# A change to a kernel

A Trainium2 kernel in raw Bass. Each change is traced through the code before it is run; then its result is given, and at the end why.

## The inputs

From the reference program:

~~~python
kernel_name = 'mk_vit_tower_postln_d1_tok_img1024_r4_8a078d'
~~~

The reference program's inputs, by name, type and shape:

~~~text
x: float32 [16, 3, 96, 96]
L0_tok_W: float32 [768, 256]
L0_attn_ln1_g: float32 [256]
L0_attn_ln1_b: float32 [256]
L0_attn_Wqkv: float32 [256, 768]
L0_attn_bqkv: float32 [768]
L0_attn_Wo: float32 [256, 256]
L0_attn_bo: float32 [256]
L0_attn_ln2_g: float32 [256]
L0_attn_ln2_b: float32 [256]
L0_attn_W1: float32 [256, 1024]
L0_attn_b1: float32 [1024]
L0_attn_W2: float32 [1024, 256]
L0_attn_b2: float32 [256]
L0_ffn_W1: float32 [8, 256, 1024]
L0_ffn_b1: float32 [8, 1024]
L0_ffn_W2: float32 [8, 1024, 256]
L0_ffn_b2: float32 [8, 256]
L0_ffn_Wr: float32 [256, 8]
L0_ffn_br: float32 [8]
~~~

## The kernel

This version passes the check below. Parts that the changes do not touch are left out, as marked.

~~~python
from contextlib import ExitStack
import numpy as np
import concourse.bass as bass
from concourse.bass import ds
from concourse import mybir
ALU = mybir.AluOpType
ACT = mybir.ActivationFunctionType
F32 = mybir.dt.float32
BF16 = mybir.dt.bfloat16
I32 = mybir.dt.int32
AX = mybir.AxisListType.X
P = 128
IMGS, SEQ, D, H, HD = 16, 36, 256, 16, 16
TOK = IMGS * SEQ
KT = D // P
TILES = [(t, min(P, TOK - t)) for t in range(0, TOK, P)]
NT = len(TILES)
PATCH_K = 3 * 16 * 16 // P
F = 1024
FT = F // P
E = 8
PAIRS = IMGS // 2
HG = 3
GROUPS = [(o, min(HG, H - o)) for o in range(0, H, HG)]
VW = HD + 1
CH = P
NCH = (TOK - E) // CH + E
EXP_W = KT * F + FT * D
EB_W = F + D
ROW_W = D + 2
EPS = 1e-5
NEG = -1e30
def const_layout():
    at, out = 0, {}
    for name, w in (("ident", P), ("headmask", 4), ("cos", NT * HD), ("sin", NT * HD), ("before", P), ("ones", P),
                    ("vmask", H * VW), ("causal", 8 * SEQ), ("id64", 64), ("valid", NT), ("tokno", NT), ("thr", E * NT),
                    ("upto", E * E), ("chunkno", NCH * E), ("eidx", E)):
        out[name] = (at, at + w)
        at += w
    return out, at
def shape_constants():
    lay, width = const_layout()
    c = np.zeros((P, width), np.float32)
    p = np.arange(P)
    def put(name, a):
        lo, hi = lay[name]
        c[:, lo:hi] = np.broadcast_to(a, (P,) + a.shape[1:]).reshape(P, hi - lo)
    put("ident", np.eye(P))
    put("headmask", ((p[:, None] % 64) // HD == np.arange(4)[None, :]).astype(np.float32))
    inv = 1.0 / 10000.0 ** (np.arange(0, HD, 2, dtype=np.float32) / np.float32(HD))
    pos = ((p[:, None] + P * np.arange(NT)[None, :]) % SEQ).astype(np.float32)
    ang = pos[:, :, None] * np.concatenate([inv, inv]).astype(np.float32)[None, None, :]
    sign = np.where(np.arange(HD) < HD // 2, -1.0, 1.0)
    put("cos", np.cos(ang))
    put("sin", np.sin(ang) * sign)
    put("before", (p[:, None] < p[None, :]).astype(np.float32))
    put("ones", np.ones((P, P)))
    vm = (p[:, None] // SEQ == np.arange(H)[None, :] % HG).astype(np.float32)
    put("vmask", np.repeat(vm, VW, axis=1))
    q = p % 64
    ca = np.where((q[:, None] < SEQ) & (np.arange(SEQ)[None, :] > q[:, None]), NEG, 0.0)
    put("causal", np.tile(ca, (1, 8)))
    put("id64", (q[:, None] == np.arange(64)[None, :]).astype(np.float32))
    put("valid", (p[:, None] + P * np.arange(NT)[None, :] < TOK).astype(np.float32))
    put("tokno", p[:, None] + P * np.arange(NT)[None, :] + 1.0)
    put("thr", np.tile(CH * np.arange(NT), E)[None, :])
    put("upto", (np.arange(E)[None, :] <= np.arange(E)[:, None]).astype(np.float32).reshape(1, -1))
    put("chunkno", np.repeat(np.arange(NCH), E)[None, :])
    put("eidx", np.arange(E)[None, :])
    return c
def tower(nc, xT_d, tokw_d, wqkv_d, wo_d, w1_d, w2_d, we_d, wr_d, rows_d, cols_d, eb_d, const_d, out_d):
    ctx = ExitStack()
    with ctx:
        def sb(name, shape, dt=F32):
            return ctx.enter_context(nc.sbuf_tensor(name, shape, dt))
        def sem(name):
            return ctx.enter_context(nc.semaphore(name))
        lay, cw = const_layout()
        const = sb("const", [P, cw])
        def cst(name):
            return const[:, lay[name][0]:lay[name][1]]
        ident = cst("ident")
        xs_dram = nc.dram_tensor("chunk_rows", [NCH * CH, ROW_W], F32, kind="Internal").ap()
        eb_dram = nc.dram_tensor("expert_bias_parts", [3, E * EB_W], BF16, kind="Internal").ap()
        v_dram = nc.dram_tensor("v_scratch", [TOK, D], F32, kind="Internal").ap()
        RES = 3
        we = sb("expert_w", [P, E * EXP_W])
        early = we[:, RES * EXP_W:E * EXP_W]
        at = [0]
        def carve(n):
            at[0] += n
            assert at[0] <= (E - RES) * EXP_W
            return early[:, at[0] - n:at[0]]
        vb = carve(IMGS * H * VW).rearrange("p (i o c) -> p i o c", i=IMGS, o=H)
        vrep = carve(IMGS * D).rearrange("p (i c) -> p i c", i=IMGS)
        tokw = carve(PATCH_K * D).rearrange("p (k n) -> p k n", k=PATCH_K)
        wqkv = carve(KT * 3 * D).rearrange("p (k n) -> p k n", k=KT)
        at[0] = 3 * EXP_W
        km_f = carve(KT * 4 * TOK)
        km = km_f.rearrange("p (t h n) -> p t h n", t=KT, h=4)
        xT = km_f[:, 0:PATCH_K * TOK].rearrange("p (k n) -> p k n", k=PATCH_K)
        hidT = km_f[:, 0:FT * TOK].rearrange("p (k n) -> p k n", k=FT)
        wo = sb("wo", [P, KT, D])
        w1 = carve(KT * F).rearrange("p (k n) -> p k n", k=KT)
        w2 = sb("w2", [P, FT, D])
        wr = sb("wr", [P, KT, E])
        rows = sb("rows", [P, 5 * D + E])
        cols = sb("cols", [P, 4 * KT + FT])
        res = sb("res", [P, NT, D])
        mid = sb("mid", [P, NT, D])
        pay = sb("pay", [P, NT, ROW_W])
        x2 = carve(NT * D).rearrange("p (i c) -> p i c", i=NT)
        nT = sb("nT", [P, KT, TOK])
        oT = nT
# ... lines 115 to 117 left out
        XE_END = ROW_W + D + 2 * F
        scr = sb("scr", [P, XE_END + E * EB_W // 2])
        nrm = [x2, scr[:, 0:NT * D].rearrange("p (i c) -> p i c", i=NT), pay]
        qk = scr[:, 0:1024].rearrange("p (b n) -> p b n", b=2)
        ropec = scr[:, 1024:2048].rearrange("p (b n) -> p b n", b=2)
        ropes = scr[:, 2048:3072].rearrange("p (b n) -> p b n", b=2)
        vt = scr[:, 3072:3584].rearrange("p (b n) -> p b n", b=2)
        QTW = TOK + 32
        qT = scr[:, 3584:3584 + KT * QTW].rearrange("p (t n) -> p t n", t=KT)
        dif = scr[:, 0:1152].rearrange("p (b n) -> p b n", b=2)
        prob = scr[:, 1152:2304].rearrange("p (b n) -> p b n", b=2)
        pT = scr[:, 4800:4800 + 1536].rearrange("p (b g n) -> p b g n", b=2, g=len(GROUPS))
        on = scr[:, 6336:6848].rearrange("p (b n) -> p b n", b=2)
        xe = scr[:, 0:ROW_W]
        xeT = scr[:, ROW_W:ROW_W + D].rearrange("p (k n) -> p k n", k=KT)
        eg = scr[:, ROW_W + D:ROW_W + D + F]
        egT = scr[:, ROW_W + D + F:XE_END].rearrange("p (k n) -> p k n", k=FT)
        ez = res[:, 0, :]
        eout = res[:, 1, :]
        xk = mid[:, :, :].rearrange("p i c -> p (i c)")
        ebr = scr[0:3, XE_END:XE_END + E * EB_W // 2].bitcast(BF16)
        zero = pay[:, 0, :]
        est = sb("est", [P, 16])
        eti = sb("eti", [P, 1], I32)
        EBP = E * EB_W // P
# ... lines 143 to 153 left out
        tmp = sb("tmp", [P, NCH * E])
        meta = sb("meta", [P, NCH + 1])
        metai = sb("metai", [P, NCH + 1], I32)
        row = sb("row", [P, NT])
        rowi = sb("rowi", [P, NT], I32)
        mx = sb("mx", [P, 2, H])
        rinv = sb("rinv", [P, 2, H])
        caus = sb("caus", [P, 8 * SEQ], BF16)
        id64 = sb("id64b", [P, 64], BF16)
        bank = [ctx.enter_context(nc.psum_tensor(f"bank{b}", [P, 512], F32)) for b in range(4)]
        bank45 = ctx.enter_context(nc.psum_tensor("bank45", [P, 1024], F32))
        bank += [bank45[:, 0:512], bank45[:, 512:1024]]
        bank += [ctx.enter_context(nc.psum_tensor(f"bank{b}", [P, 512], F32)) for b in (6, 7)]
        xt_in = [sem(f"xt_in{k}") for k in range(PATCH_K)]
        const_in = sem("const_in")
        rows_in = sem("rows_in")
        wqkv_in = sem("wqkv_in")
        mlp_in = sem("mlp_in")
        vt_out = [sem(f"vt_out{i}") for i in range(NT)]
        vrep_in = sem("vrep_in")
        out_st = sem("out_st")
        tok_mm = sem("tok_mm")
        res_ready = sem("res_ready")
        dve = sem("dve")
        pl = sem("pl")
        nrm_ready = [sem(f"nrm_ready{l}") for l in range(3)]
        nT_mm = [sem(f"nT_mm{l}") for l in range(3)]
# ... lines 181 to 193 left out
        vb_ready = sem("vb_ready")
# ... lines 195 to 200 left out
        on_ready = sem("on_ready")
        oT_mm = sem("oT_mm")
        oT_ready = sem("oT_ready")
# ... lines 204 to 211 left out
        we_in = [sem(f"we_in{e}") for e in range(E)]
# ... lines 213 to 242 left out
        def inverse_root(eng, link, vh, y, a, b, var):
            link(eng.tensor_scalar(vh, var, EPS, -0.5, ALU.add, ALU.mult))
            link(eng.tensor_scalar(y.bitcast(I32), vh.bitcast(I32), -0.5, float(0x5F3759DF - 0x40400000),
                                   ALU.mult, ALU.add))
            for _ in range(3):
                if y.shape[1] == 1:
                    link(eng.scalar_tensor_tensor(out=b, in0=y, scalar=y, in1=vh, op0=ALU.mult, op1=ALU.mult))
                else:
                    link(eng.tensor_tensor(a, y, y, ALU.mult))
                    link(eng.tensor_tensor(b, a, vh, ALU.mult))
                link(eng.scalar_tensor_tensor(out=y, in0=b, scalar=1.5, in1=y, op0=ALU.add, op1=ALU.mult))
        def chunks_in_use(eng):
            eng.wait_ge(meta_ready, 2)
            return eng.value_load(metai[0:1, NCH:NCH + 1], min_val=1, max_val=NCH)
        @block.sync
        def _(sp):
# ... lines 259 to 262 left out
            sp.dma_start(cols[:, :], cols_d).then_inc(const_in, 16)
            sp.dma_start(rows[:, :], rows_d.broadcast_to((P, 5 * D + E))).then_inc(rows_in, 16)
            sp.dma_start(wqkv[:, :, :], wqkv_d).then_inc(wqkv_in, 16)
            sp.dma_start(wo[:, :, :], wo_d).then_inc(mlp_in, 16)
            sp.dma_start(w1[:, :, :], w1_d).then_inc(mlp_in, 16)
            sp.dma_start(w2[:, :, :], w2_d).then_inc(mlp_in, 16)
            sp.dma_start(wr[:, :, :], wr_d).then_inc(mlp_in, 16)
            sp.dma_start(ebf[:, 0, :], eb_d).then_inc(eb_in, 16)
            sp.wait_ge(zero_ready, 1)
            sp.dma_start(xs_dram.rearrange("(c p) d -> p c d", p=CH),
                         zero.rearrange("p (o d) -> p o d", o=1).broadcast_to((P, NCH, ROW_W)))\
                .then_inc(rows_cleared, 16)
            for e in range(RES):
                sp.dma_start(we[:, e * EXP_W:(e + 1) * EXP_W], we_d[e]).then_inc(we_in[e], 16)
            for i, (t0, n) in enumerate(TILES):
                sp.wait_ge(vt_ready, i + 1)
                sp.dma_start(v_dram[t0:t0 + n, :], vt[0:n, i % 2, :]).then_inc(vt_out[i], 16)
            for i in range(NT):
                sp.wait_ge(vt_out[i], 16)
            for j in range(HG):
                sp.dma_start(vrep[SEQ * j:SEQ * (j + 1), :, :],
                             v_dram.rearrange("(i k) c -> k i c", k=SEQ)).then_inc(vrep_in, 16)
            sp.wait_ge(eb_split, 3)
            sp.dma_start(eb_dram.rearrange("s (p c) -> p s c", p=P), ebp[:, :, :]).then_inc(ebp_out, 16)
            sp.wait_ge(av_mm, PAIRS)
            sp.wait_ge(ebp_out, 16)
            for e in range(RES, 6):
                sp.dma_start(we[:, e * EXP_W:(e + 1) * EXP_W], we_d[e]).then_inc(we_in[e], 16)
            sp.wait_ge(oT_ready, PAIRS)
            sp.dma_start(ebr, eb_dram).then_inc(ebr_in, 16)
            sp.wait_ge(down_mm, NT)
            sp.wait_ge(hx_ready, NT)
            for e in range(6, E):
                sp.dma_start(we[:, e * EXP_W:(e + 1) * EXP_W], we_d[e]).then_inc(we_in[e], 16)
            n_chunks = chunks_in_use(sp)
            sp.wait_ge(xs_out, 16 * NT)
# ... lines 299 to 305 left out
        def _(pe):
            def transpose_tile(l, i):
                t0, n = TILES[i]
                b = bank[(1 if l == 2 else 5) + i % 2]
                pe.wait_ge(nrm_ready[l], i + 1)
                if i >= 2:
                    pe.wait_ge(nT_ready[l], i - 1)
                for k in range(KT):
                    last = pe.transpose(b[:, k * P:k * P + n], nrm[l][0:n, i, k * P:(k + 1) * P], ident[0:n, 0:n])
                last.then_inc(nT_mm[l], 1)
# ... lines 316 to 341 left out
            def turn_qk(i):
                t0, n = TILES[i]
                pe.wait_ge(rope_ready, i + 1)
                if i == 0:
                    pe.wait_ge(res_ready, NT)
                else:
                    pe.wait_ge(qT_ready, i)
                    pe.wait_ge(km_ready, i)
                for j in range(4):
                    last = pe.transpose(bank[4 + 3 * (j // 2)][:, (j % 2) * P:(j % 2) * P + n], ropec[0:n, i % 2, j * P:(j + 1) * P],
                                        ident[0:n, 0:n])
                last.then_inc(qkT_mm, 1)
            transpose_tile(0, 0)
# ... lines 355 to 362 left out
            def scores(p):
                if p == 0:
                    pe.wait_ge(qT_ready, NT)
                    pe.wait_ge(km_ready, NT)
                    pe.wait_ge(qpad_ready, 1)
                    pe.wait_ge(mask_ready, 2)
                    pe.wait_ge(vt_ready, NT)
                if p >= 2:
                    pe.wait_ge(dif_ready, p - 1)
                for im in range(2):
                    q0 = (2 * p + im) * SEQ
                    for half in range(2):
                        s = bank[2 * (p % 2) + half][64 * im:64 * im + 64, :]
                        r = slice(64 * half, 64 * half + 64)
                        pe.matmul(s[:, 0:8 * SEQ], id64[r, :], caus[r, :], start=True, stop=False,
                                  skip_group_check=True)
                        for t in range(KT):
                            last = pe.matmul(s[:, t * 4 * SEQ:(t + 1) * 4 * SEQ], qT[r, t, q0:q0 + 64],
                                             km[r, t, :, q0:q0 + SEQ], start=False, stop=True, skip_group_check=True)
                last.then_inc(score_mm, 1)
            def turn_probs(p):
                pe.wait_ge(prob_ready, p + 1)
                if p >= 1:
                    pe.wait_ge(pT_ready, p)
                else:
                    pe.wait_ge(nT_ready[0], NT)
                for g, (o, nh) in enumerate(GROUPS):
                    last = pe.transpose(bank45[0:nh * SEQ, g * P:(g + 1) * P],
                                        prob[:, p % 2, o * SEQ:(o + nh) * SEQ], ident)
                last.then_inc(pT_mm, 1)
            def values(p):
                pe.wait_ge(pT_ready, p + 1)
                pe.wait_ge(vb_ready, p + 1)
                if p >= 1:
                    pe.wait_ge(on_ready, p)
                for im in range(2):
                    for g, (o, nh) in enumerate(GROUPS):
                        last = pe.matmul(bank[6][64 * im:64 * im + 64, o * VW:(o + nh) * VW],
                                         pT[0:nh * SEQ, p % 2, g, 64 * im:64 * im + 64],
                                         vb[0:nh * SEQ, 2 * p + im, o:o + nh, :], start=True, stop=True)
                last.then_inc(av_mm, 1)
            def turn_out(p):
                pe.wait_ge(on_ready, p + 1)
                if p >= 1:
                    pe.wait_ge(oT_ready, p)
                for k in range(KT):
                    last = pe.transpose(bank[7][:, k * P:(k + 1) * P], on[:, p % 2, k * P:(k + 1) * P], ident)
                last.then_inc(oT_mm, 1)
            for p in range(PAIRS + 3):
                if p < PAIRS:
                    scores(p)
                if 1 <= p <= PAIRS:
                    turn_probs(p - 1)
                if 2 <= p <= PAIRS + 1:
                    values(p - 2)
                if 3 <= p:
                    turn_out(p - 3)
            def out_proj(i):
                t0, n = TILES[i]
                if i == 0:
                    pe.wait_ge(mlp_in, 64)
                    pe.wait_ge(dif_ready, PAIRS)
                    pe.wait_ge(pT_ready, PAIRS)
                    pe.wait_ge(oT_ready, PAIRS)
                for k in range(KT):
                    last = pe.matmul(bank[i][0:n, 0:D], oT[:, k, t0:t0 + n], wo[:, k, :],
                                     start=(k == 0), stop=(k == KT - 1))
                last.then_inc(wo_mm, 1)
            for i in range(NT):
                out_proj(i)
            HT = TOK // 2
            half_tiles = [-(-HT * (s + 1) // P) for s in range(2)]
            for s in range(2):
                for i in range(half_tiles[s - 1] if s else 0, half_tiles[s]):
                    transpose_tile(1, i)
                pe.wait_ge(nT_ready[1], half_tiles[s])
                for j in range(FT):
# ... lines 440 to 447 left out
                    last.then_inc(up_mm, 1)
            for i, (t0, n) in enumerate(TILES):
                pe.wait_ge(hid_ready, FT if t0 + n <= HT else 2 * FT)
                if i == 1:
                    pe.wait_ge(nT_ready[1], NT)
                for j in range(FT):
                    last = pe.matmul(bank[(4 + i) % 8][0:n, 0:D], hidT[:, j, t0:t0 + n], w2[:, j, :],
                                     start=(j == 0), stop=(j == FT - 1))
                last.then_inc(down_mm, 1)
            for i in range(NT):
                transpose_tile(2, i)
            for i, (t0, n) in enumerate(TILES):
                pe.wait_ge(nT_ready[2], i + 1)
                for k in range(KT):
                    last = pe.matmul(bank[3][0:n, i * E:(i + 1) * E], nT[:, k, t0:t0 + n], wr[:, k, :],
                                     start=(k == 0), stop=(k == KT - 1))
            last.then_inc(logit_mm, 1)
            pe.wait_ge(onehot_ready, 1)
            pe.wait_ge(bf_ready, 2)
            for i in range(NT + 1):
                for j in range(min(i + 1, NT)):
                    last = pe.matmul(bank[4][:, i * E:(i + 1) * E], beforeb[:, :] if j == i else onesb[:, :],
                                     onehotb[:, j, :], start=(j == 0), stop=(j == min(i, NT - 1)))
            last.then_inc(rank_mm, 1)
            def turn_rows(c):
                pe.wait_ge(xe_in, 16 * (c + 1))
                for k in range(KT):
                    last = pe.transpose(bank[5][:, k * P:(k + 1) * P], xe[:, k * P:(k + 1) * P], ident)
                last.then_inc(xeT_mm, 1)
            def expert_up(c, e):
                pe.wait_ge(xeT_ready, c + 1)
                for s in range(2):
                    pe.matmul(bank[s][:, :], onesb[0:3, :], ebr[:, ds(e * EB_W + s * 512, 512)],
                              start=True, stop=False)
                    for k in range(KT):
                        last = pe.matmul(bank[s][:, :], xeT[:, k, :], we[:, ds(e * EXP_W + k * F + s * 512, 512)],
                                         start=False, stop=(k == KT - 1))
                    last.then_inc(eup_mm[s], 1)
            def turn_hidden(done):
                for s in range(2):
                    pe.wait_ge(eg_ready[s], done)
                    for j in range(4 * s, 4 * s + 4):
                        last = pe.transpose(bank[2 + s][:, (j % 4) * P:(j % 4 + 1) * P], eg[:, j * P:(j + 1) * P],
                                            ident)
                    last.then_inc(egT_mm[s], 1)
            def expert_down(done, e):
                pe.wait_ge(egT_ready[0], done)
                pe.wait_ge(y_room, done)
                pe.matmul(bank[6][:, 0:D], onesb[0:3, :], ebr[:, ds(e * EB_W + F, D)], start=True, stop=False)
                for j in range(FT):
                    if j == 4:
                        pe.wait_ge(egT_ready[1], done)
                    last = pe.matmul(bank[6][:, 0:D], egT[:, j, :], we[:, ds(e * EXP_W + KT * F + j * D, D)],
                                     start=False, stop=(j == FT - 1))
                last.then_inc(ey_mm, 1)
            n_chunks = chunks_in_use(pe)
            def expert_of(c):
                return pe.value_load(metai[0:1, ds(c, 1)], min_val=0, max_val=E - 1)
            pe.wait_ge(ebr_in, 16)
            for e in range(E):
                pe.wait_ge(we_in[e], 16)
            turn_rows(0)
            expert_up(0, expert_of(0))
# ... lines 511 to 523 left out
        def _(v):
            count = [0]
            def link(ins):
                count[0] += 1
                ins.then_inc(dve, 1)
                v.wait_ge(dve, count[0])
            def stats(src, i):
                n = TILES[i][1]
                link(v.bn_stats(bst[0:n, i, :], src[0:n, i, :]))
                v.bn_aggr(mv[0:n, i, :], bst[0:n, i, :]).then_inc(stat_ready, 1)
            seen = [0]
            def normalise(l, src, lo, hi):
                seen[0] += hi - lo
                v.wait_ge(stat_ready, seen[0])
                vh, y, a, b = (nw[:, j, lo:hi] for j in range(4))
                inverse_root(v, link, vh, y, a, b, mv[:, lo:hi, 1])
                for i in range(lo, hi):
                    n = TILES[i][1]
                    v.tensor_scalar(nrm[l][0:n, i, 0:D], src[0:n, i, :], mv[0:n, i, 0:1], nw[0:n, 1, i:i + 1],
                                    ALU.subtract, ALU.mult).then_inc(nrm_ready[l], 1)
            def empty_qkv(i):
                t0, n = TILES[i]
                v.wait_ge(qk_mm, i + 1)
                if i == 0:
                    v.wait_ge(rows_in, 16)
                if i >= 2:
                    v.wait_ge(ropec_ready, i - 1)
                v.tensor_tensor(qk[0:n, i % 2, :], bank[2 * (i % 2)][0:n, :], rows[0:n, 0:2 * D],
                                ALU.add).then_inc(qk_ready, 1)
                v.wait_ge(v_mm, i + 1)
                if i >= 2:
                    v.wait_ge(vt_out[i - 2], 16)
                v.tensor_tensor(vt[0:n, i % 2, :], bank[2 * (i % 2) + 1][0:n, 0:D], rows[0:n, 2 * D:3 * D],
                                ALU.add).then_inc(vt_ready, 1)
                v.wait_ge(qk_ready, i + 1)
                if i >= 2:
                    v.wait_ge(rope_ready, i - 1)
                q4 = qk[0:n, i % 2, :].rearrange("p (h a c) -> p h a c", a=2, c=HD // 2)
                s4 = ropes[0:n, i % 2, :].rearrange("p (h a c) -> p h a c", a=2, c=HD // 2)
                sn = cst("sin")[0:n, i * HD:(i + 1) * HD].rearrange("p (o a c) -> p o a c", o=1, a=2)
                for a in range(2):
                    last = v.tensor_tensor(s4[:, :, a, :], q4[:, :, 1 - a, :],
                                           sn[:, :, a, :].broadcast_to((n, 2 * H, HD // 2)), ALU.mult)
                last.then_inc(ropes_ready, 1)
            def mask_keys(i):
                t0, n = TILES[i]
                v.wait_ge(qkT_mm, i + 1)
                for t in range(KT):
                    src = bank[7][:, t * P:t * P + n].rearrange("p (o n) -> p o n", o=1).broadcast_to((P, 4, n))
                    hm = cst("headmask").rearrange("p (h o) -> p h o", o=1).broadcast_to((P, 4, n))
                    last = v.tensor_tensor(km[:, t, :, t0:t0 + n], src, hm, ALU.mult)
                last.then_inc(km_ready, 1)
            link(v.memset(mv[:, :, :], 1.0))
# ... lines 577 to 587 left out
            def soft_in(p):
                v.wait_ge(score_mm, p + 1)
                if p == 0:
                    v.wait_ge(qkT_mm, NT)
                    v.wait_ge(ropec_ready, NT)
                if p >= 2:
                    v.wait_ge(prob_ready, p - 1)
                for half in range(2):
                    s = bank[2 * (p % 2) + half][:, 0:8 * SEQ].rearrange("p (h k) -> p h k", k=SEQ)
                    link(v.tensor_reduce(mx[:, p % 2, 8 * half:8 * half + 8], s, AX, ALU.max))
                for half in range(2):
                    s = bank[2 * (p % 2) + half][:, 0:8 * SEQ].rearrange("p (h k) -> p h k", k=SEQ)
                    m = mx[:, p % 2, 8 * half:8 * half + 8].rearrange("p (h o) -> p h o", o=1).broadcast_to((P, 8, SEQ))
                    d = dif[:, p % 2, half * 8 * SEQ:(half + 1) * 8 * SEQ].rearrange("p (h k) -> p h k", k=SEQ)
                    last = v.tensor_tensor(d, s, m, ALU.subtract)
                last.then_inc(dif_ready, 1)
            def soft_out(p):
                v.wait_ge(av_mm, p + 1)
                o3 = bank[6][:, 0:H * VW].rearrange("p (o c) -> p o c", c=VW)
                link(v.reciprocal(rinv[:, p % 2, :], o3[:, :, HD]))
                if p >= 2:
                    v.wait_ge(oT_mm, p - 1)
                v.tensor_tensor(on[:, p % 2, :].rearrange("p (o c) -> p o c", c=HD), o3[:, :, 0:HD],
                                rinv[:, p % 2, :].rearrange("p (h o) -> p h o", o=1).broadcast_to((P, H, HD)),
                                ALU.mult).then_inc(on_ready, 1)
            for p in range(PAIRS + 2):
                if p < PAIRS:
                    soft_in(p)
                if p >= 2:
                    soft_out(p - 2)
            for lo, hi in ((0, 3), (3, NT)):
                for i in range(lo, hi):
                    n = TILES[i][1]
                    v.wait_ge(wo_mm, i + 1)
                    v.wait_ge(mid_ready, i + 1)
                    v.tensor_tensor(x2[0:n, i, :], bank[i][0:n, 0:D], mid[0:n, i, :], ALU.add).then_inc(x2_ready, 1)
                    v.wait_ge(x2_ready, i + 1)
                    stats(x2, i)
                normalise(1, x2, lo, hi)
            v.wait_ge(rows_cleared, 16)
            for lo, hi in ((0, NT - 1), (NT - 1, NT)):
                for i in range(lo, hi):
                    n = TILES[i][1]
                    v.wait_ge(down_mm, i + 1)
                    v.wait_ge(hx_ready, i + 1)
                    link(v.tensor_tensor(mid[0:n, i, :], bank[(4 + i) % 8][0:n, 0:D], res[0:n, i, :], ALU.add))
                    stats(mid, i)
                normalise(2, mid, lo, hi)
            lgb = [P, NT, E]
            v.tensor_copy(pay[:, :, D + 1], cst("tokno")).then_inc(pay_ready, 1)
            v.wait_ge(logit_mm, 1)
            full = NT - 1
# ... lines 640 to 655 left out
            valid = cst("valid").rearrange("p (i o) -> p i o", o=1).broadcast_to(lgb)
            v.tensor_tensor(onehotb[:, :, :], onehot[:, :, :], valid, ALU.mult).then_inc(onehot_ready, 1)
            v.wait_ge(expl_ready, 1)
            link(v.tensor_reduce(gate[:, :], lg[:, :, :], AX, ALU.add))
            v.reciprocal(pay[:, :, D], gate[:, :]).then_inc(pay_ready, 1)
            v.wait_ge(rank_mm, 1)
            v.wait_ge(onehot_ready, 1)
# ... lines 663 to 686 left out
            def keep_rows(c):
                v.wait_ge(xeT_mm, c + 1)
                v.tensor_copy(xeT[:, :, :].rearrange("p k n -> p (k n)"), bank[5][:, 0:2 * P]).then_inc(xeT_ready, 1)
                v.tensor_copy(xk[:, ds(((c + 1) % 4) * ROW_W, ROW_W)], xe).then_inc(xk_ready, 1)
            def keep_hidden(done):
                for s in range(2):
                    v.wait_ge(egT_mm[s], done)
                    v.tensor_copy(egT[:, 4 * s:4 * s + 4, :].rearrange("p k n -> p (k n)"), bank[2 + s][:, :])\
                        .then_inc(egT_ready[s], 1)
            def step(j, done, ins):
                ins.then_inc(estep[j], 1)
                v.wait_ge(estep[j], done)
            def finish(done):
                kept = (done % 4) * ROW_W
                at_step = [0]
                def link_step(ins):
                    step(at_step[0], done, ins)
                    at_step[0] += 1
                v.wait_ge(eout_room, done)
                v.wait_ge(ey_mm, done)
                v.scalar_tensor_tensor(out=ez, in0=bank[6][:, 0:D], scalar=xk[:, ds(kept + D, 1)],
                                       in1=xk[:, ds(kept, D)], op0=ALU.mult, op1=ALU.add).then_inc(y_room, 1)
                v.wait_ge(y_room, done + 1)
                link_step(v.bn_stats(est[:, 0:6], ez))
# ... lines 711 to 713 left out
                v.scalar_tensor_tensor(out=eti[:, :], in0=xk[:, ds(kept + D + 1, 1)], scalar=-1.0,
                                       in1=est[:, 12:13], op0=ALU.add, op1=ALU.add).then_inc(eout_ready, 1)
                v.tensor_scalar(eout, ez, est[:, 6:7], est[:, 9:10], ALU.subtract, ALU.mult).then_inc(eout_ready, 1)
            v.sem_inc(y_room, 1)
            v.sem_inc(eout_room, 1)
# ... lines 719 to 729 left out
        def _(a):
# ... lines 731 to 733 left out
            def affine_T(l, i, g, b):
                t0, n = TILES[i]
                a.wait_ge(nT_mm[l], i + 1)
                for k in range(KT):
                    last = a.activation(nT[:, k, t0:t0 + n], bank[5 + i % 2][:, k * P:k * P + n], ACT.Identity,
                                        scale=cols[:, g * KT + k:g * KT + k + 1],
                                        bias=cols[:, b * KT + k:b * KT + k + 1])
                last.then_inc(nT_ready[l], 1)
            def copy_qT(i):
                t0, n = TILES[i]
                a.wait_ge(qkT_mm, i + 1)
                a.activation(qT[:, :, t0:t0 + n], bank[4][:, 0:2 * P].rearrange("p (t n) -> p t n", t=KT)[:, :, 0:n],
                             ACT.Copy).then_inc(qT_ready, 1)
# ... lines 747 to 755 left out
            def exps(p):
                a.wait_ge(dif_ready, p + 1)
                if p == 0:
                    a.wait_ge(rope_ready, NT)
                    a.wait_ge(qkT_mm, NT)
                if p >= 2:
                    a.wait_ge(pT_mm, p - 1)
                a.activation(prob[:, p % 2, :], dif[:, p % 2, :], ACT.Exp, scale=float(HD) ** -0.5)\
                    .then_inc(prob_ready, 1)
            def copy_pT(p):
                a.wait_ge(pT_mm, p + 1)
                if p >= 2:
                    a.wait_ge(av_mm, p - 1)
                full = len(GROUPS) - 1
                a.activation(pT[0:HG * SEQ, p % 2, 0:full, :].rearrange("p g n -> p (g n)"),
                             bank45[0:HG * SEQ, 0:full * P], ACT.Copy)
                nh = GROUPS[full][1]
                a.activation(pT[0:nh * SEQ, p % 2, full, :], bank45[0:nh * SEQ, full * P:(full + 1) * P],
                             ACT.Copy).then_inc(pT_ready, 1)
            def copy_oT(p):
                a.wait_ge(oT_mm, p + 1)
                src = bank[7][:, 0:2 * P].rearrange("p (t i q) -> p t i q", t=KT, i=2)[:, :, :, 0:SEQ]
                dst = oT[:, :, 2 * p * SEQ:(2 * p + 2) * SEQ].rearrange("p t (i q) -> p t i q", i=2)
                a.activation(dst, src, ACT.Copy).then_inc(oT_ready, 1)
            for p in range(PAIRS + 3):
                if p < PAIRS:
                    exps(p)
                if 1 <= p <= PAIRS:
                    copy_pT(p - 1)
                if p >= 3:
                    copy_oT(p - 3)
            HT = TOK // 2
# ... lines 788 to 806 left out
            def gelu(c):
                for s in range(2):
                    a.wait_ge(eup_mm[s], c + 1)
                    a.activation(eg[:, s * 512:(s + 1) * 512], bank[s][:, :], ACT.Gelu).then_inc(eg_ready[s], 1)
# ... lines 811 to 815 left out
        def _(g):
            g.memset(zero, 0.0).then_inc(zero_ready, 1)
            g.wait_ge(const_in, 32)
            g.tensor_copy(beforeb[:, :], cst("before")).then_inc(bf_ready, 1)
            g.tensor_copy(onesb[:, :], cst("ones")).then_inc(bf_ready, 1)
            g.tensor_copy(caus[:, :], cst("causal")).then_inc(mask_ready, 1)
            g.tensor_copy(id64[:, :], cst("id64")).then_inc(mask_ready, 1)
            g.memset(qT[:, :, TOK:QTW], 0.0).then_inc(qpad_ready, 1)
            for i, (t0, n) in enumerate(TILES):
                g.wait_ge(qk_ready, i + 1)
                if i >= 2:
                    g.wait_ge(qkT_mm, i - 1)
                cs = cst("cos")[0:n, i * HD:(i + 1) * HD].rearrange("p (o c) -> p o c", o=1).broadcast_to((n, 2 * H, HD))
                g.tensor_tensor(ropec[0:n, i % 2, :].rearrange("p (h c) -> p h c", c=HD),
                                qk[0:n, i % 2, :].rearrange("p (h c) -> p h c", c=HD), cs, ALU.mult)\
                    .then_inc(ropec_ready, 1)
                g.wait_ge(ropec_ready, i + 1)
# ... lines 833 to 836 left out
            for s in range(3):
                g.tensor_copy(ebp[:, s, :], ebf[:, s, :]).then_inc(eb_split, 1)
                g.wait_ge(eb_split, s + 1)
                if s < 2:
                    g.tensor_tensor(ebf[:, s + 1, :], ebf[:, s, :], ebp[:, s, :], ALU.subtract).then_inc(pl, 1)
                    g.wait_ge(pl, s + 1)
            R = HG * SEQ
            vm = cst("vmask")[0:R, :].rearrange("p (i o c) -> p i o c", i=1, c=VW)
            g.tensor_copy(vb[0:R, :, :, HD], vm[:, :, :, HD].broadcast_to((R, IMGS, H))).then_inc(pl, 1)
            g.wait_ge(vrep_in, 16 * HG)
            for p in range(PAIRS):
                src = vrep[0:R, 2 * p:2 * p + 2, :].rearrange("p i (o c) -> p i o c", c=HD)
                g.tensor_tensor(vb[0:R, 2 * p:2 * p + 2, :, 0:HD], src, vm[:, :, :, 0:HD].broadcast_to((R, 2, H, HD)), ALU.mult)\
                    .then_inc(vb_ready, 1)
            for i, (t0, n) in enumerate(TILES):
                g.wait_ge(res_ready, i + 1)
                g.tensor_tensor(mid[0:n, i, :], res[0:n, i, :], rows[0:n, 3 * D:4 * D], ALU.add).then_inc(mid_ready, 1)
            for i, (t0, n) in enumerate(TILES):
                g.wait_ge(x2_ready, i + 1)
                g.tensor_tensor(res[0:n, i, :], res[0:n, i, :], x2[0:n, i, :], ALU.add).then_inc(pl, 1)
                g.wait_ge(pl, i + 4)
                g.tensor_tensor(res[0:n, i, :], res[0:n, i, :], rows[0:n, 4 * D:5 * D], ALU.add).then_inc(hx_ready, 1)
            g.wait_ge(row_ready, 1)
            g.wait_ge(pay_ready, 2)
            g.wait_ge(rows_cleared, 16)
            for i, (t0, n) in enumerate(TILES):
                g.indirect_dma_start(xs_dram, bass.IndirectOffsetOnAxis(rowi[0:n, i:i + 1], 0), pay[0:n, i, :], None)\
                    .then_inc(xs_out, 16)
            n_chunks = chunks_in_use(g)
            def store(done):
                g.wait_ge(eout_ready, 2 * done)
                g.sem_inc(store_begun, 1)
                g.indirect_dma_start(out_d, bass.IndirectOffsetOnAxis(eti[:, 0:1], 0), eout, None,
                                     bounds_check=TOK - 1, oob_is_err=False).then_inc(out_st, 16)
                g.wait_ge(out_st, 16 * done)
                g.sem_inc(eout_room, 1)
# ... lines 873 to 876 left out
def kernel(x, L0_tok_W, L0_attn_ln1_g, L0_attn_ln1_b, L0_attn_Wqkv, L0_attn_bqkv, L0_attn_Wo, L0_attn_bo,
# ... lines 878 to 881 left out
    def on_partitions(w):
        w = np.asarray(w)
        return w.reshape(-1, P, w.shape[-1]).transpose(1, 0, 2)
# ... lines 885 to 891 left out
    rows = np.concatenate([np.asarray(L0_attn_bqkv)[qkv_cols], np.asarray(L0_attn_bo), np.asarray(L0_attn_b2),
                           np.asarray(L0_ffn_br)])[None, :]
# ... lines 894 to 904 left out
    args = [nc.dram_tensor(k + "_in", a.shape, F32, kind="ExternalInput").ap() for k, a in arrays.items()]
    out = nc.dram_tensor("out", (TOK, D), F32, kind="ExternalOutput").ap()
# ... lines 907 to 910 left out
~~~

## The check

Each version is built for the chip and then run in the instruction-level simulator with its race detector on. The run must end, and the outputs must be finite and agree with the reference within bounds. A version can fail by a data race, a semaphore race, a deadlock, NaN or inf, wrong values, a read of memory that it has not written, or a refusal by the build. The simulator fills memory that was never written with NaN and refuses most reads of bytes that still belong to an earlier tile.

## Change 1, to the kernel above

~~~diff
--- before.py
+++ after.py
@@ -23,6 +23,9 @@
 HG = 3
 GROUPS = [(o, min(HG, H - o)) for o in range(0, H, HG)]
 VW = HD + 1
+HB = 3 * HG
+OT_AT = 2 * HB * VW
+HO = 2 * HB
 CH = P
 NCH = (TOK - E) // CH + E
 EXP_W = KT * F + FT * D
@@ -33,7 +36,7 @@
 def const_layout():
     at, out = 0, {}
     for name, w in (("ident", P), ("headmask", 4), ("cos", NT * HD), ("sin", NT * HD), ("before", P), ("ones", P),
-                    ("vmask", H * VW), ("causal", 8 * SEQ), ("id64", 64), ("valid", NT), ("tokno", NT), ("thr", E * NT),
+                    ("vmask", HO * VW), ("causal", 8 * SEQ), ("id64", 64), ("valid", NT), ("tokno", NT), ("thr", E * NT),
                     ("upto", E * E), ("chunkno", NCH * E), ("eidx", E)):
         out[name] = (at, at + w)
         at += w
@@ -55,7 +58,7 @@
     put("sin", np.sin(ang) * sign)
     put("before", (p[:, None] < p[None, :]).astype(np.float32))
     put("ones", np.ones((P, P)))
-    vm = (p[:, None] // SEQ == np.arange(H)[None, :] % HG).astype(np.float32)
+    vm = (p[:, None] // SEQ == np.arange(HO)[None, :] % HG).astype(np.float32)
     put("vmask", np.repeat(vm, VW, axis=1))
     q = p % 64
     ca = np.where((q[:, None] < SEQ) & (np.arange(SEQ)[None, :] > q[:, None]), NEG, 0.0)
@@ -91,7 +94,7 @@
             at[0] += n
             assert at[0] <= (E - RES) * EXP_W
             return early[:, at[0] - n:at[0]]
-        vb = carve(IMGS * H * VW).rearrange("p (i o c) -> p i o c", i=IMGS, o=H)
+        vb = carve(IMGS * HO * VW).rearrange("p (i o c) -> p i o c", i=IMGS, o=HO)
         vrep = carve(IMGS * D).rearrange("p (i c) -> p i c", i=IMGS)
         tokw = carve(PATCH_K * D).rearrange("p (k n) -> p k n", k=PATCH_K)
         wqkv = carve(KT * 3 * D).rearrange("p (k n) -> p k n", k=KT)
@@ -121,13 +124,13 @@
         qk = scr[:, 0:1024].rearrange("p (b n) -> p b n", b=2)
         ropec = scr[:, 1024:2048].rearrange("p (b n) -> p b n", b=2)
         ropes = scr[:, 2048:3072].rearrange("p (b n) -> p b n", b=2)
-        vt = scr[:, 3072:3584].rearrange("p (b n) -> p b n", b=2)
+        vt = mid
         QTW = TOK + 32
         qT = scr[:, 3584:3584 + KT * QTW].rearrange("p (t n) -> p t n", t=KT)
         dif = scr[:, 0:1152].rearrange("p (b n) -> p b n", b=2)
         prob = scr[:, 1152:2304].rearrange("p (b n) -> p b n", b=2)
         pT = scr[:, 4800:4800 + 1536].rearrange("p (b g n) -> p b g n", b=2, g=len(GROUPS))
-        on = scr[:, 6336:6848].rearrange("p (b n) -> p b n", b=2)
+        on = scr[:, 6336:6336 + 2 * HO * HD].rearrange("p (b n) -> p b n", b=2)
         xe = scr[:, 0:ROW_W]
         xeT = scr[:, ROW_W:ROW_W + D].rearrange("p (k n) -> p k n", k=KT)
         eg = scr[:, ROW_W + D:ROW_W + D + F]
@@ -157,13 +160,14 @@
         row = sb("row", [P, NT])
         rowi = sb("rowi", [P, NT], I32)
         mx = sb("mx", [P, 2, H])
-        rinv = sb("rinv", [P, 2, H])
+        rinv = sb("rinv", [P, 2, HO])
         caus = sb("caus", [P, 8 * SEQ], BF16)
         id64 = sb("id64b", [P, 64], BF16)
         bank = [ctx.enter_context(nc.psum_tensor(f"bank{b}", [P, 512], F32)) for b in range(4)]
         bank45 = ctx.enter_context(nc.psum_tensor("bank45", [P, 1024], F32))
         bank += [bank45[:, 0:512], bank45[:, 512:1024]]
-        bank += [ctx.enter_context(nc.psum_tensor(f"bank{b}", [P, 512], F32)) for b in (6, 7)]
+        bank67 = ctx.enter_context(nc.psum_tensor("bank67", [P, 1024], F32))
+        bank += [bank67[:, 0:512], bank67[:, 512:1024]]
         xt_in = [sem(f"xt_in{k}") for k in range(PATCH_K)]
         const_in = sem("const_in")
         rows_in = sem("rows_in")
@@ -272,16 +276,16 @@
             sp.dma_start(xs_dram.rearrange("(c p) d -> p c d", p=CH),
                          zero.rearrange("p (o d) -> p o d", o=1).broadcast_to((P, NCH, ROW_W)))\
                 .then_inc(rows_cleared, 16)
-            for e in range(RES):
-                sp.dma_start(we[:, e * EXP_W:(e + 1) * EXP_W], we_d[e]).then_inc(we_in[e], 16)
             for i, (t0, n) in enumerate(TILES):
                 sp.wait_ge(vt_ready, i + 1)
-                sp.dma_start(v_dram[t0:t0 + n, :], vt[0:n, i % 2, :]).then_inc(vt_out[i], 16)
+                sp.dma_start(v_dram[t0:t0 + n, :], vt[0:n, i, :]).then_inc(vt_out[i], 16)
             for i in range(NT):
                 sp.wait_ge(vt_out[i], 16)
             for j in range(HG):
                 sp.dma_start(vrep[SEQ * j:SEQ * (j + 1), :, :],
                              v_dram.rearrange("(i k) c -> k i c", k=SEQ)).then_inc(vrep_in, 16)
+            for e in range(RES):
+                sp.dma_start(we[:, e * EXP_W:(e + 1) * EXP_W], we_d[e]).then_inc(we_in[e], 16)
             sp.wait_ge(eb_split, 3)
             sp.dma_start(eb_dram.rearrange("s (p c) -> p s c", p=P), ebp[:, :, :]).then_inc(ebp_out, 16)
             sp.wait_ge(av_mm, PAIRS)
@@ -369,15 +373,16 @@
                     pe.wait_ge(vt_ready, NT)
                 if p >= 2:
                     pe.wait_ge(dif_ready, p - 1)
-                for im in range(2):
-                    q0 = (2 * p + im) * SEQ
-                    for half in range(2):
-                        s = bank[2 * (p % 2) + half][64 * im:64 * im + 64, :]
-                        r = slice(64 * half, 64 * half + 64)
-                        pe.matmul(s[:, 0:8 * SEQ], id64[r, :], caus[r, :], start=True, stop=False,
+                for half in range(2):
+                    s = [bank[2 * (p % 2) + half][64 * im:64 * im + 64, :] for im in range(2)]
+                    r = slice(64 * half, 64 * half + 64)
+                    for im in range(2):
+                        pe.matmul(s[im][:, 0:8 * SEQ], id64[r, :], caus[r, :], start=True, stop=False,
                                   skip_group_check=True)
-                        for t in range(KT):
-                            last = pe.matmul(s[:, t * 4 * SEQ:(t + 1) * 4 * SEQ], qT[r, t, q0:q0 + 64],
+                    for t in range(KT):
+                        for im in range(2):
+                            q0 = (2 * p + im) * SEQ
+                            last = pe.matmul(s[im][:, t * 4 * SEQ:(t + 1) * 4 * SEQ], qT[r, t, q0:q0 + 64],
                                              km[r, t, :, q0:q0 + SEQ], start=False, stop=True, skip_group_check=True)
                 last.then_inc(score_mm, 1)
             def turn_probs(p):
@@ -392,43 +397,46 @@
                 last.then_inc(pT_mm, 1)
             def values(p):
                 pe.wait_ge(pT_ready, p + 1)
-                pe.wait_ge(vb_ready, p + 1)
+                pe.wait_ge(vb_ready, p + 2)
                 if p >= 1:
                     pe.wait_ge(on_ready, p)
-                for im in range(2):
-                    for g, (o, nh) in enumerate(GROUPS):
-                        last = pe.matmul(bank[6][64 * im:64 * im + 64, o * VW:(o + nh) * VW],
-                                         pT[0:nh * SEQ, p % 2, g, 64 * im:64 * im + 64],
-                                         vb[0:nh * SEQ, 2 * p + im, o:o + nh, :], start=True, stop=True)
+                if p >= 2:
+                    pe.wait_ge(oT_ready, p - 1)
+                for g, (o, nh) in enumerate(GROUPS):
+                    dst = bank[6 + g // 3][:, 0:2 * HB * VW].rearrange("p (i n) -> p i n", i=2)
+                    last = pe.matmul(dst[:, :, (g % 3) * HG * VW:(g % 3 + 1) * HG * VW], pT[0:nh * SEQ, p % 2, g, :],
+                                     vb[0:nh * SEQ, 2 * p:2 * p + 2, o:o + HG, :].rearrange("p i o c -> p i (o c)"),
+                                     start=True, stop=True)
                 last.then_inc(av_mm, 1)
             def turn_out(p):
                 pe.wait_ge(on_ready, p + 1)
-                if p >= 1:
-                    pe.wait_ge(oT_ready, p)
                 for k in range(KT):
-                    last = pe.transpose(bank[7][:, k * P:(k + 1) * P], on[:, p % 2, k * P:(k + 1) * P], ident)
+                    last = pe.transpose(bank[6 + k][:, OT_AT:OT_AT + P], on[:, p % 2, k * P:(k + 1) * P], ident)
                 last.then_inc(oT_mm, 1)
-            for p in range(PAIRS + 3):
-                if p < PAIRS:
-                    scores(p)
-                if 1 <= p <= PAIRS:
-                    turn_probs(p - 1)
-                if 2 <= p <= PAIRS + 1:
-                    values(p - 2)
-                if 3 <= p:
-                    turn_out(p - 3)
             def out_proj(i):
                 t0, n = TILES[i]
                 if i == 0:
                     pe.wait_ge(mlp_in, 64)
                     pe.wait_ge(dif_ready, PAIRS)
+                if i == 4:
                     pe.wait_ge(pT_ready, PAIRS)
-                    pe.wait_ge(oT_ready, PAIRS)
+                pe.wait_ge(oT_ready, -(-(t0 + n) // (2 * SEQ)))
                 for k in range(KT):
                     last = pe.matmul(bank[i][0:n, 0:D], oT[:, k, t0:t0 + n], wo[:, k, :],
                                      start=(k == 0), stop=(k == KT - 1))
                 last.then_inc(wo_mm, 1)
-            for i in range(NT):
+            for p in range(PAIRS + 3):
+                if p < PAIRS:
+                    scores(p)
+                if 3 <= p:
+                    turn_out(p - 3)
+                if 1 <= p <= PAIRS:
+                    turn_probs(p - 1)
+                if 2 <= p <= PAIRS + 1:
+                    values(p - 2)
+                if p >= PAIRS:
+                    out_proj(p - PAIRS)
+            for i in range(3, NT):
                 out_proj(i)
             HT = TOK // 2
             half_tiles = [-(-HT * (s + 1) // P) for s in range(2)]
@@ -454,13 +462,18 @@
                     last = pe.matmul(bank[(4 + i) % 8][0:n, 0:D], hidT[:, j, t0:t0 + n], w2[:, j, :],
                                      start=(j == 0), stop=(j == FT - 1))
                 last.then_inc(down_mm, 1)
-            for i in range(NT):
-                transpose_tile(2, i)
-            for i, (t0, n) in enumerate(TILES):
+            def logits(i):
+                t0, n = TILES[i]
                 pe.wait_ge(nT_ready[2], i + 1)
                 for k in range(KT):
                     last = pe.matmul(bank[3][0:n, i * E:(i + 1) * E], nT[:, k, t0:t0 + n], wr[:, k, :],
                                      start=(k == 0), stop=(k == KT - 1))
+                return last
+            transpose_tile(2, 0)
+            for i in range(1, NT):
+                transpose_tile(2, i)
+                logits(i - 1)
+            last = logits(NT - 1)
             last.then_inc(logit_mm, 1)
             pe.wait_ge(onehot_ready, 1)
             pe.wait_ge(bf_ready, 2)
@@ -551,9 +564,7 @@
                 v.tensor_tensor(qk[0:n, i % 2, :], bank[2 * (i % 2)][0:n, :], rows[0:n, 0:2 * D],
                                 ALU.add).then_inc(qk_ready, 1)
                 v.wait_ge(v_mm, i + 1)
-                if i >= 2:
-                    v.wait_ge(vt_out[i - 2], 16)
-                v.tensor_tensor(vt[0:n, i % 2, :], bank[2 * (i % 2) + 1][0:n, 0:D], rows[0:n, 2 * D:3 * D],
+                v.tensor_tensor(vt[0:n, i, :], bank[2 * (i % 2) + 1][0:n, 0:D], rows[0:n, 2 * D:3 * D],
                                 ALU.add).then_inc(vt_ready, 1)
                 v.wait_ge(qk_ready, i + 1)
                 if i >= 2:
@@ -603,13 +614,23 @@
                 last.then_inc(dif_ready, 1)
             def soft_out(p):
                 v.wait_ge(av_mm, p + 1)
-                o3 = bank[6][:, 0:H * VW].rearrange("p (o c) -> p o c", c=VW)
-                link(v.reciprocal(rinv[:, p % 2, :], o3[:, :, HD]))
                 if p >= 2:
                     v.wait_ge(oT_mm, p - 1)
-                v.tensor_tensor(on[:, p % 2, :].rearrange("p (o c) -> p o c", c=HD), o3[:, :, 0:HD],
-                                rinv[:, p % 2, :].rearrange("p (h o) -> p h o", o=1).broadcast_to((P, H, HD)),
-                                ALU.mult).then_inc(on_ready, 1)
+                o4 = bank67[:, :].rearrange("p (b n) -> p b n", b=2)[:, :, 0:2 * HB * VW]\
+                    .rearrange("p b (i o c) -> p b i o c", i=2, c=VW)
+                for im in range(2):
+                    r = slice(64 * im, 64 * im + 64)
+                    last = v.reciprocal(rinv[r, p % 2, :].rearrange("p (b h) -> p b h", b=2), o4[r, :, im, :, HD])
+                link(last)
+                for im in range(2):
+                    r = slice(64 * im, 64 * im + 64)
+                    for b in range(2):
+                        last = v.tensor_tensor(
+                            on[r, p % 2, b * HB * HD:(b + 1) * HB * HD].rearrange("p (o c) -> p o c", c=HD),
+                            o4[r, b, im, :, 0:HD],
+                            rinv[r, p % 2, b * HB:(b + 1) * HB].rearrange("p (h o) -> p h o", o=1)
+                            .broadcast_to((64, HB, HD)), ALU.mult)
+                last.then_inc(on_ready, 1)
             for p in range(PAIRS + 2):
                 if p < PAIRS:
                     soft_in(p)
@@ -774,7 +795,8 @@
                              ACT.Copy).then_inc(pT_ready, 1)
             def copy_oT(p):
                 a.wait_ge(oT_mm, p + 1)
-                src = bank[7][:, 0:2 * P].rearrange("p (t i q) -> p t i q", t=KT, i=2)[:, :, :, 0:SEQ]
+                src = bank67[:, :].rearrange("p (t n) -> p t n", t=KT)[:, :, OT_AT:OT_AT + P]\
+                    .rearrange("p t (i q) -> p t i q", i=2)[:, :, :, 0:SEQ]
                 dst = oT[:, :, 2 * p * SEQ:(2 * p + 2) * SEQ].rearrange("p t (i q) -> p t i q", i=2)
                 a.activation(dst, src, ACT.Copy).then_inc(oT_ready, 1)
             for p in range(PAIRS + 3):
@@ -842,11 +864,12 @@
                     g.wait_ge(pl, s + 1)
             R = HG * SEQ
             vm = cst("vmask")[0:R, :].rearrange("p (i o c) -> p i o c", i=1, c=VW)
-            g.tensor_copy(vb[0:R, :, :, HD], vm[:, :, :, HD].broadcast_to((R, IMGS, H))).then_inc(pl, 1)
+            g.tensor_copy(vb[0:R, :, :, HD], vm[:, :, :, HD].broadcast_to((R, IMGS, HO))).then_inc(pl, 1)
+            g.memset(vb[0:R, :, H:HO, 0:HD], 0.0).then_inc(vb_ready, 1)
             g.wait_ge(vrep_in, 16 * HG)
             for p in range(PAIRS):
                 src = vrep[0:R, 2 * p:2 * p + 2, :].rearrange("p i (o c) -> p i o c", c=HD)
-                g.tensor_tensor(vb[0:R, 2 * p:2 * p + 2, :, 0:HD], src, vm[:, :, :, 0:HD].broadcast_to((R, 2, H, HD)), ALU.mult)\
+                g.tensor_tensor(vb[0:R, 2 * p:2 * p + 2, 0:H, 0:HD], src, vm[:, :, 0:H, 0:HD].broadcast_to((R, 2, H, HD)), ALU.mult)\
                     .then_inc(vb_ready, 1)
             for i, (t0, n) in enumerate(TILES):
                 g.wait_ge(res_ready, i + 1)
~~~

### Trace

1. Hunks in order.
   - Constants: HB = 9, OT_AT = 2*9*17 = 306, HO = 18.
   - `vmask` is widened to 18 heads; `vb` is carved for 18 heads.
   - `vt` becomes `mid`; `on` grows to 2*288 columns; `rinv` grows to 18 heads.
   - `bank67` replaces banks 6 and 7.
   - SP moves the expert loads for 0..2 after the `vrep` loads; `vt` is indexed by i.
   - `scores` is reordered by half, with images alternating.
   - `values` writes both images over banks 6 and 7 and waits for `vb_ready` p+2 and `oT_ready` p-1.
   - `turn_out` writes columns 306:434 of banks 6 and 7 and loses its `oT_ready` wait.
   - `out_proj` moves partly into the pair loop; logits interleave with the last transposes.
   - `empty_qkv` loses a `vt_out` wait; `soft_out` reads `bank67` by image half; `copy_oT` reads `bank67`.
   - GpSimd adds a memset of the padding heads of `vb`.

2. Space. The carve is 16*18*17 = 4896, then 4096 + 1536 + 1536, which totals 12064. EXP_W is 2048 + 2048 = 4096, so `at[0] = 3 * EXP_W` is 12288 and the regions do not meet. `on` ends at 6336 + 576 = 6912. `scr` holds 2562 + 5120 = 7682 columns, so `on` fits. Outside these, `const` grows 136 bytes and `rinv` 16. Buffers in left-out lines 143 to 153 cannot be placed, so nothing is concluded about them.

3. `vt = mid`. Can GpSimd's `mid` write meet a store that still reads `vt`? SP waits for every `vt_out[i]` at 16 before issuing `vrep`, and GpSimd runs `g.wait_ge(vrep_in, 16 * HG)` before writing `mid`. That chain closes it. Each tile now has its own slot, so dropping the `vt_out[i - 2]` wait loses nothing.

4. SP order. The three expert loads have no consumer before the expert phase, and the stores of `vt` do not wait for them. No cycle appears.

5. `scores`. Each image has its own 64-partition half, hence its own quadrants. The `start=True` mask matmul of a half precedes both of that half's t passes. Clearing bits for image 1 does not touch image 0's quadrants, because the Trainium skill's PSUM page gives the zero region as the bank times the quadrants written. The sums stay right.

6. `values` shapes. GROUPS are o = 0, 3, 6, 9, 12, 15 with nh = 3, 3, 3, 3, 3, 1. For g = 0 the output is bank 6, both images, columns 0:51 of 153. For g = 3 it is bank 7, the same columns. For g = 5 it is bank 7, columns 102:153, with `pT[0:36, ...]` and `vb[0:36, ..., 15:18, :]`. The output is 128 by 2 by 51 in one bank, so it is legal, and every column of 0:306 gets written. `vb_ready` ends at 1 + 8 = 9, and `values(7)` asks for 9, so the count is reached.

7. What do padding heads 16 and 17 hold? The memset makes their 16 value columns 0.0. Their HD column comes from `vm[:, :, :, HD]`, whose constant is `p[:, None] // SEQ == np.arange(HO)[None, :] % HG`. Head 16 gives 1, so it is one only on partitions 36..71. Head 17 gives 2, so only on partitions 72..107. Group 5 contracts just `0:nh * SEQ` = 0..35. On those rows both columns are 0, so the denominators of heads 16 and 17 are exactly 0 on every query row of both images.

8. Does anything skip these heads in `soft_out`? The reciprocal takes `o4[r, :, im, :, HD]`, two banks by 9 heads, all 18. In bank 7 (b = 1) the local heads 7 and 8 are heads 16 and 17. So `rinv` takes 1/0 = inf there. The multiply runs for b = 1 over all HB heads, so it forms 0 * inf = NaN in `on` columns 256:288. `turn_out` reads only `k * P:(k + 1) * P` for k = 0, 1, that is columns 0:256, so those NaNs go no further. The outputs would stay clean of them, but inf and NaN do occur on the way. This happens for pair 0 already and on every schedule.

9. `turn_out` without its wait. `turn_out(1)` overwrites columns 306:434 of banks 6 and 7, which `copy_oT(0)` reads. PE reaches `turn_out(1)` in trip 4. Its earlier waits are:
   - `turn_probs(2)`: `prob_ready` 3 and `pT_ready` 2.
   - `values(1)`: `pT_ready` 2, `vb_ready` 3, `on_ready` 1; no `oT_ready`, since p >= 2 is false.
   - `scores(4)`: `dif_ready` 3.
   - `turn_out(1)`: `on_ready` 2.
   
   On ScalarE, `copy_oT(0)` follows `exps(3)` and `copy_pT(2)` in trip 3, which is later than everything those waits cover. DVE's `soft_out(1)` waits for `av_mm` 2, not for ScalarE. So nothing orders this overwrite. A middle pair, q = 4, has `values(4)` waiting for `oT_ready` 3, which covers copies 0..2, while `turn_out(4)` needs copy 3.

10. Bank sharing is exposed too. `values(1)` writes columns 0:306 right after `turn_out(0)` and `turn_probs(2)`, while `copy_oT(0)` may read 306:434 of the same banks. The PSUM page of the Trainium skill says two engines in one bank and quadrant collide even at disjoint columns. `soft_out(1)` on DVE can also meet that ScalarE read. These faults start at pair 1, later than step 8.

11. `out_proj` in the loop. At p = 8, tile 0 waits for `dif_ready` 8 and `oT_ready` ceil(128/72) = 2, and turns 0..5 are already issued. At p = 10, tile 2 waits for 6 with turn 7 issued. Tile 4 waits for `pT_ready` 8 before bank 4. No deadlock.

12. Logits. Transposes use banks 1 and 2, logits bank 3, and each tile waits for `nT_ready[2]` i + 1. The last tile still increments `logit_mm`. Clean.

13. Operand rules for `soft_out`: partitions start at 0 or 64, one PSUM tensor plus one SBUF tensor, three free dimensions at most. Legal, so the build is not where it stops.

14. Weighing. The zero denominators yield inf at the first `soft_out(0)`, regardless of timing. The unordered overwrite and bank conflicts follow from pair 1. If the simulator lets an unused inf and NaN pass, the race is the next failure. The forecast is a non-finite value on the way, with a data race as the close second.

Verdict before the run: it produces NaN or inf (chance of passing: 4 in 100).

### Result

The version produced NaN or inf.

~~~text
NonfiniteError: rinv has 2048 nonfinite elements, 22.22222222222222%
~~~

## Trying a fix

Steps 7 and 8 found it. The message fits soft_out's multiply for b = 1: its broadcast rinv has 64*9*16 = 9216 elements; two inf heads make 2048, 22.22%. Padding needs positive denominators, best from vmask. Steps 9 and 10 need values(p) to await oT_ready p.

~~~diff
--- before.py
+++ after.py
@@ -59,5 +59,6 @@
     put("before", (p[:, None] < p[None, :]).astype(np.float32))
     put("ones", np.ones((P, P)))
-    vm = (p[:, None] // SEQ == np.arange(HO)[None, :] % HG).astype(np.float32)
+    slot = np.where(np.arange(HO) < H, np.arange(HO) % HG, 0)
+    vm = (p[:, None] // SEQ == slot[None, :]).astype(np.float32)
     put("vmask", np.repeat(vm, VW, axis=1))
     q = p % 64
@@ -401,6 +402,6 @@
                 if p >= 1:
                     pe.wait_ge(on_ready, p)
-                if p >= 2:
-                    pe.wait_ge(oT_ready, p - 1)
+                if p >= 1:
+                    pe.wait_ge(oT_ready, p)
                 for g, (o, nh) in enumerate(GROUPS):
                     dst = bank[6 + g // 3][:, 0:2 * HB * VW].rearrange("p (i n) -> p i n", i=2)
~~~

Heads 16 and 17 now sum head 15's exponentials, so their denominators are positive and their values stay 0. values(p) follows copy_oT(p - 1), which also orders turn_out(p) a trip later. That copy needs only turn_probs(p + 1) and older work, all issued before values(p), so no cycle appears. Space and counts are unchanged. The main risk is a fault resting on left-out lines, such as another early writer of mid. Chance of passing: 85 in 100.

The patched version passed the check.

The run confirms that positive padding denominators end the reported fault. The mask edit removes the inf and the NaN themselves; by step 8 they reach no output, so for the result only the check needed that edit. Nothing ran on a chip. The mask was tested together with the new `oT_ready` wait, so that wait is not proven necessary by a run, though the code asks for it. With it `values(p)` no longer runs beside `copy_oT(p - 1)`, which reads the same banks (step 10). The batched `values` and padded heads stay.

## Why change 1 failed

The rule comes from the message: `rinv` is an intermediate buffer, and nonfinite values read from it end the run although none need reach an output. Before the change `vb` and `rinv` had 16 heads, each with a mask row in its group's contraction, so no padding head was divided.

On a chip. Only the checker objects to this; by the code and the pages no harm to the result on a chip follows (not run).

On a chip. Only the checker objects to this; by the code and the pages no harm to the result on a chip follows (not run).

The trace in hindsight. The forecast was right, decided by steps 7 and 8, which hold. Step 14 ranked the two faults rightly; the stop came where the multiply read `rinv`, after the reciprocal had written it. The second fault, steps 9 and 10, is separate from the padding and real by the code: a copy must end before its columns are overwritten, and the old `turn_out` waited for `oT_ready`. No message reports it, since the first stopped the run. In the patched version `values(p)` waits for `oT_ready` p from pair 1, and `turn_out(p)` follows it on PE. Step 12 leaves the writers of `nT_ready[2]`, partly left out, unexamined.

To carry over. When a change pads a dimension for a uniform shape, work out every padded denominator over the rows the matmul actually contracts, and check whether a later instruction reads its reciprocal, even if no output depends on it.
